# Layer 0 attention: retimed slots for next-batch projections, maxima and context transposes, shift rows and normalisation

A Trainium2 kernel in raw Bass, reviewed for correctness before it was run.

## The reference

~~~python
import numpy as np
import jax
import jax.numpy as jnp
def _softmax(x, axis=-1):
    return jax.nn.softmax(x, axis=axis)
def _gelu(x):
    return jax.nn.gelu(x, approximate=True)
def _silu(x):
    return jax.nn.silu(x)
def _sigmoid(x):
    return jax.nn.sigmoid(x)
def _layernorm(x, axis=-1, eps=1e-05):
    m = jnp.mean(x, axis=axis, keepdims=True)
    v = jnp.var(x, axis=axis, keepdims=True)
    return (x - m) / jnp.sqrt(v + eps)
def _scatter_add(tgt, idx, src, axis=0):
    return tgt.at[idx].add(src)
def _segment_sum(src, seg, n):
    return jax.ops.segment_sum(src, seg, n)
kernel_name = 'mk_prb_d2_jaxref_r8_b279f3'
def setup_inputs(seed: int=0):
    np.random.seed(seed)
    _w = jnp.asarray
    def _L0_attn_setup():
        import jax, jax.numpy as jnp
        import numpy as np
        EMBED_DIM = 128
        NUM_HEADS = 16
        HEAD_DIM = EMBED_DIM // NUM_HEADS
        key = jax.random.key(seed)
        k0, k1, k2, k3, k4 = jax.random.split(key, 5)
        B, S = (1, 512)
        scale = 1.0 / np.sqrt(EMBED_DIM)
        x = jax.random.normal(k0, (B, S, EMBED_DIM), dtype=jnp.float32)
        Wqkv = jax.random.normal(k1, (EMBED_DIM, 3 * EMBED_DIM), dtype=jnp.float32) * scale
        bqkv = jax.random.normal(k2, (3 * EMBED_DIM,), dtype=jnp.float32) * 0.02
        Wout = jax.random.normal(k3, (EMBED_DIM, EMBED_DIM), dtype=jnp.float32) * scale
        bout = jax.random.normal(k4, (EMBED_DIM,), dtype=jnp.float32) * 0.02
        return {'x': x, 'Wqkv': Wqkv, 'bqkv': bqkv, 'Wout': Wout, 'bout': bout}
    _L0_attn_in = _L0_attn_setup()
    def _L0_ffn_setup():
        import jax, jax.numpy as jnp
        import numpy as np
        TOP_K = 2
        key = jax.random.key(seed)
        k1, k2, k3 = jax.random.split(key, 3)
        B, S, D, E = (8, 256, 128, 8)
        x = jax.random.normal(k1, (B, S, D), dtype=jnp.float32)
        gate_w = jax.random.normal(k2, (E, D), dtype=jnp.float32) * (1.0 / np.sqrt(D))
        gate_b = jnp.zeros((E,), dtype=jnp.float32)
        expert_w = jax.random.normal(k3, (E, D, D), dtype=jnp.float32) * (1.0 / np.sqrt(D))
        expert_b = jnp.zeros((E, D), dtype=jnp.float32)
        return {'x': x, 'gate_w': gate_w, 'gate_b': gate_b, 'expert_w': expert_w, 'expert_b': expert_b}
    _L0_ffn_in = _L0_ffn_setup()
    def _L1_attn_setup():
        import jax, jax.numpy as jnp
        import numpy as np
        B, S, H = (2, 256, 128)
        NUM_HEADS = 16
        HEAD_DIM = H // NUM_HEADS
        key = jax.random.key(seed)
        ks = jax.random.split(key, 5)
        sc = 1.0 / np.sqrt(H)
        return {'hidden_states': jax.random.normal(ks[0], (B, S, H), jnp.float32), 'Wq': jax.random.normal(ks[1], (H, H), jnp.float32) * sc, 'bq': jnp.zeros((H,), jnp.float32), 'Wk': jax.random.normal(ks[2], (H, H), jnp.float32) * sc, 'bk': jnp.zeros((H,), jnp.float32), 'Wv': jax.random.normal(ks[3], (H, H), jnp.float32) * sc, 'bv': jnp.zeros((H,), jnp.float32), 'Wg': jax.random.normal(ks[4], (H, 1), jnp.float32) * sc, 'bg': jnp.zeros((1,), jnp.float32)}
    _L1_attn_in = _L1_attn_setup()
    def _L1_ffn_setup():
        import jax, jax.numpy as jnp
        import numpy as np
        H, F, E_SHARED, E_ROUTED, K = (128, 512, 1, 8, 2)
        def _expert(x, w_up, w_down):
            h = jax.nn.gelu(jnp.einsum('bsh,hf->bsf', x, w_up), approximate=False)
            return jnp.einsum('bsf,fh->bsh', h, w_down)
        key = jax.random.key(seed)
        ks = jax.random.split(key, 6)
        x = jax.random.normal(ks[0], (4, 256, H), dtype=jnp.float32)
        s = 0.02
        shared_up = jax.random.normal(ks[1], (E_SHARED, H, F), dtype=jnp.float32) * s
        shared_down = jax.random.normal(ks[2], (E_SHARED, F, H), dtype=jnp.float32) * s
        routed_up = jax.random.normal(ks[3], (E_ROUTED, H, F), dtype=jnp.float32) * s
        routed_down = jax.random.normal(ks[4], (E_ROUTED, F, H), dtype=jnp.float32) * s
        router_w = jax.random.normal(ks[5], (H, E_ROUTED), dtype=jnp.float32) * s
        return {'x': x, 'shared_up': shared_up, 'shared_down': shared_down, 'routed_up': routed_up, 'routed_down': routed_down, 'router_w': router_w}
    _L1_ffn_in = _L1_ffn_setup()
    _d = {'L0_attn_x': _L0_attn_in['x'], 'L0_attn_Wqkv': _L0_attn_in['Wqkv'], 'L0_attn_bqkv': _L0_attn_in['bqkv'], 'L0_attn_Wout': _L0_attn_in['Wout'], 'L0_attn_bout': _L0_attn_in['bout'], 'L0_ffn_gate_w': _L0_ffn_in['gate_w'], 'L0_ffn_gate_b': _L0_ffn_in['gate_b'], 'L0_ffn_expert_w': _L0_ffn_in['expert_w'], 'L0_ffn_expert_b': _L0_ffn_in['expert_b'], 'L1_attn_Wq': _L1_attn_in['Wq'], 'L1_attn_bq': _L1_attn_in['bq'], 'L1_attn_Wk': _L1_attn_in['Wk'], 'L1_attn_bk': _L1_attn_in['bk'], 'L1_attn_Wv': _L1_attn_in['Wv'], 'L1_attn_bv': _L1_attn_in['bv'], 'L1_attn_Wg': _L1_attn_in['Wg'], 'L1_attn_bg': _L1_attn_in['bg'], 'L1_ffn_shared_up': _L1_ffn_in['shared_up'], 'L1_ffn_shared_down': _L1_ffn_in['shared_down'], 'L1_ffn_routed_up': _L1_ffn_in['routed_up'], 'L1_ffn_routed_down': _L1_ffn_in['routed_down'], 'L1_ffn_router_w': _L1_ffn_in['router_w']}
    _x0 = _d['L0_attn_x']
    _d['L0_attn_x'] = jax.random.normal(jax.random.fold_in(jax.random.key(seed), 1), (8, 512, 128), dtype=_x0.dtype)
    del _x0
    return _d
def reference(L0_attn_x, L0_attn_Wqkv, L0_attn_bqkv, L0_attn_Wout, L0_attn_bout, L0_ffn_gate_w, L0_ffn_gate_b, L0_ffn_expert_w, L0_ffn_expert_b, L1_attn_Wq, L1_attn_bq, L1_attn_Wk, L1_attn_bk, L1_attn_Wv, L1_attn_bv, L1_attn_Wg, L1_attn_bg, L1_ffn_shared_up, L1_ffn_shared_down, L1_ffn_routed_up, L1_ffn_routed_down, L1_ffn_router_w):
    def _L0_attn_ref(x, Wqkv, bqkv, Wout, bout):
        import jax, jax.numpy as jnp
        import numpy as np
        EMBED_DIM = 128
        NUM_HEADS = 16
        HEAD_DIM = EMBED_DIM // NUM_HEADS
        B, S, E = x.shape
        H, D = (NUM_HEADS, HEAD_DIM)
        qkv = x @ Wqkv + bqkv
        qkv = qkv.reshape(B, S, 3, H, D)
        q, k, v = (qkv[:, :, 0], qkv[:, :, 1], qkv[:, :, 2])
        softmax_scale = 1.0 / np.sqrt(D)
        scores = jnp.einsum('bthd,bshd->bhts', q, k * softmax_scale)
        causal_mask = jnp.triu(jnp.full((S, S), -10000.0, dtype=scores.dtype), 1)
        scores = scores + causal_mask
        attention = jax.nn.softmax(scores, axis=-1)
        context = jnp.einsum('bhts,bshd->bthd', attention, v)
        out = context.reshape(B, S, E) @ Wout + bout
        return out
    def _L0_ffn_ref(x, gate_w, gate_b, expert_w, expert_b):
        import jax, jax.numpy as jnp
        import numpy as np
        TOP_K = 2
        gate = jnp.einsum('bsd,ed->bse', x, gate_w) + gate_b
        _, idx = jax.lax.top_k(gate, TOP_K)
        E = gate_w.shape[0]
        flat_idx = idx.reshape(-1)
        counts = jnp.zeros((E,), dtype=x.dtype).at[flat_idx].add(1.0)
        expert_out = jax.nn.relu(jnp.einsum('bsd,ehd->bseh', x, expert_w) + expert_b)
        total = flat_idx.size
        out = jnp.einsum('bseh,e->bsh', expert_out, counts) / total
        return out
    def _L1_attn_ref(hidden_states, Wq, bq, Wk, bk, Wv, bv, Wg, bg):
        import jax, jax.numpy as jnp
        import numpy as np
        B, S, H = (2, 256, 128)
        NUM_HEADS = 16
        HEAD_DIM = H // NUM_HEADS
        b, s, h = hidden_states.shape
        g = jax.nn.sigmoid(hidden_states @ Wg + bg)
        Z_I = g
        Z_J = jnp.swapaxes(g, 1, 2)
        res = (1.0 - Z_I) * jnp.maximum(1.0 - Z_I - Z_J, 0.0) + Z_I * jnp.minimum(1.0 - Z_I + Z_J, 1.0)
        idx = jnp.arange(s)
        abs_ij = jnp.abs(idx[:, None] - idx[None, :]).astype(hidden_states.dtype)
        base = jnp.asarray(s - 2, hidden_states.dtype)
        scope = jnp.power(base, 1.0 - g) + 2.0 - abs_ij
        scope = jnp.clip(scope, 1e-32, 1.0)
        penalties = res * scope
        log_pen = jnp.log(jnp.maximum(penalties, 1e-32))
        def split_heads(x):
            return x.reshape(b, s, NUM_HEADS, HEAD_DIM).transpose(0, 2, 1, 3)
        q = split_heads(hidden_states @ Wq + bq)
        k = split_heads(hidden_states @ Wk + bk)
        v = split_heads(hidden_states @ Wv + bv)
        scores = jnp.einsum('bhqd,bhkd->bhqk', q, k) / np.sqrt(HEAD_DIM)
        scores = scores + log_pen[:, None, :, :]
        probs = jax.nn.softmax(scores, axis=-1)
        ctx = jnp.einsum('bhqk,bhkd->bhqd', probs, v)
        ctx = ctx.transpose(0, 2, 1, 3).reshape(b, s, h)
        return ctx
    def _L1_ffn_ref(x, shared_up, shared_down, routed_up, routed_down, router_w):
        import jax, jax.numpy as jnp
        import numpy as np
        H, F, E_SHARED, E_ROUTED, K = (128, 512, 1, 8, 2)
        def _expert(x, w_up, w_down):
            h = jax.nn.gelu(jnp.einsum('bsh,hf->bsf', x, w_up), approximate=False)
            return jnp.einsum('bsf,fh->bsh', h, w_down)
        shared_out = jnp.zeros_like(x)
        for i in range(E_SHARED):
            shared_out = shared_out + _expert(x, shared_up[i], shared_down[i])
        probs = jax.nn.softmax(jnp.einsum('bsh,he->bse', x, router_w), axis=-1)
        top_k_prob, top_k_idx = jax.lax.top_k(probs, K)
        onehot = jax.nn.one_hot(top_k_idx, E_ROUTED, dtype=x.dtype)
        gates = jnp.einsum('bsk,bske->bse', top_k_prob, onehot)
        routed_out = jnp.zeros_like(x)
        for e in range(E_ROUTED):
            y = _expert(x, routed_up[e], routed_down[e])
            routed_out = routed_out + gates[..., e:e + 1] * y
        return shared_out + routed_out + x
    x = L0_attn_x
    xn = _layernorm(x, axis=-1)
    x = x + _L0_attn_ref(xn, L0_attn_Wqkv, L0_attn_bqkv, L0_attn_Wout, L0_attn_bout) + _L0_ffn_ref(xn, L0_ffn_gate_w, L0_ffn_gate_b, L0_ffn_expert_w, L0_ffn_expert_b)
    xn = _layernorm(x, axis=-1)
    x = x + _L1_attn_ref(xn, L1_attn_Wq, L1_attn_bq, L1_attn_Wk, L1_attn_bk, L1_attn_Wv, L1_attn_bv, L1_attn_Wg, L1_attn_bg) + _L1_ffn_ref(xn, L1_ffn_shared_up, L1_ffn_shared_down, L1_ffn_routed_up, L1_ffn_routed_down, L1_ffn_router_w)
    return x
_drawn_inputs = setup_inputs
def setup_inputs(seed=0):
    import zlib
    import numpy as np
    out = dict(_drawn_inputs(seed))
    spreads = {'L0_ffn_gate_b': (0.0, 0.282),
     'L0_ffn_expert_b': (0.0, 0.295),
     'L1_attn_bq': (0.0, 0.664),
     'L1_attn_bk': (0.0, 2.0),
     'L1_attn_bv': (0.0, 0.276)}
    factors = {'L1_ffn_routed_up': 8.0,
     'L1_ffn_routed_down': 8.0,
     'L1_ffn_router_w': 8.0,
     'L1_ffn_shared_up': 3.778,
     'L1_ffn_shared_down': 3.708}
    for name, (base, spread) in spreads.items():
        noise = np.random.default_rng([zlib.crc32(name.encode()), seed]).standard_normal(out[name].shape)
        drawn = base * np.exp(spread * noise) if base else spread * noise
        out[name] = jnp.asarray(drawn.astype(out[name].dtype))
    for name, factor in factors.items():
        out[name] = (out[name] * factor).astype(out[name].dtype)
    return out
~~~

## The kernel before

This version passed the check below.

Parts that the change does not touch are left out, as marked.

~~~python
from contextlib import ExitStack
import numpy as np
import concourse.bass as bass
from concourse import mybir
ALU = mybir.AluOpType
ACT = mybir.ActivationFunctionType
AX = mybir.AxisListType
F32 = mybir.dt.float32
BF16 = mybir.dt.bfloat16
F16 = mybir.dt.float16
P = 128
B, S, D = 8, 512, 128
NH, HD = 16, 8
NT = B * S // P
KB = S // P
NG, HG = 4, 4
UN = KB * HG
E = 8
F = 512
FC = F // P
EPS = 1e-5
KROWS = 72
SHIFT_ROW = 96
PRING = 16
LAG = (3, 6)
TOKENS = B * S
W_SCALE, H_SCALE = 64.0, 16.0
LOADS = 15 + 4
ON_DVE = (2, 6, 10, 14)
N_POOL = UN - len(ON_DVE)
SHIFT = ((4, 5), (3, 4))
NORM = (8, 10)
SPARE = (
    {"every": {2: "maxima", 7: "contexts"},
     "next": {(0, 10): "q", (0, 12): "k", (0, 14): "v"}},
    {"every": {1: "maxima", 9: "contexts"},
     "next": {(0, 7): "q", (0, 13): "k", (0, 15): "v", (1, 7): "gate", (1, 13): "gates",
              (2, 7): "penalty0", (2, 13): "penalty1", (3, 7): "penalty2", (3, 13): "penalty3"}},
)
SCALAR_NEXT = (
    {(0, 5): "xb", (0, 11): "q", (0, 12): "q_hi", (0, 13): "k", (0, 14): "k_hi", (0, 15): "q_mid", (1, 0): "k_mid"},
    {(0, 5): "xb", (0, 8): "q", (0, 9): "q_hi", (0, 13): "q_mid", (0, 14): "k", (0, 15): "k_hi", (1, 2): "k_mid",
     (1, 8): "gate", (1, 12): "reach", (1, 14): "gates",
     (1, 15): "u0", (2, 0): "t0", (2, 1): "s0", (2, 8): "raw0", (2, 5): "u1", (2, 6): "t1", (2, 7): "s1", (2, 14): "raw1",
     (2, 11): "u2", (2, 12): "t2", (2, 13): "s2", (3, 8): "raw2", (3, 2): "u3", (3, 3): "t3", (3, 5): "s3",
     (3, 14): "raw3"},
)
VECTOR_NEXT = (
    {(0, 13): "q_res", (0, 15): "k_res", (1, 0): "v", (1, 1): "q_lo", (1, 2): "k_lo"},
    {(0, 12): "q_res", (0, 14): "q_lo", (1, 0): "v", (1, 1): "k_res", (1, 4): "k_lo", (1, 9): "gate",
     (2, 2): "sum0", (2, 3): "product0", (2, 8): "sum1", (2, 9): "product1",
     (2, 14): "sum2", (2, 15): "product2", (3, 8): "sum3", (3, 9): "product3", (3, 15): "put0"},
)
SPARE_LAST = ({(0, 14): "counts", (1, 10): "weights0", (1, 12): "weights1"}, {})
SCALAR_LAST = ({(1, 11): "weights0", (1, 13): "weights1"}, {(2, 3): "exponentials"})
VECTOR_LAST = (
    {(0, 1): "best", (0, 6): "second", (0, 10): "mask", (1, 0): "shares"},
    {(2, 1): "shifted", (2, 5): "softmax", (2, 9): "best", (2, 13): "second", (3, 1): "gates"},
)
class Chain:
    def __init__(self, eng, sem):
        self.eng, self.sem, self.base, self.k = eng, sem, 0, 0
    def link(self, ins):
        self.k += 1
        ins.then_inc(self.sem, 1)
        self.eng.wait_ge(self.sem, self.base + self.k)
    def start(self, base):
        self.base, self.k = base, 0
    def fill(self, per):
        assert self.k <= per, self.k
        if self.k < per:
            self.eng.sem_inc(self.sem, per - self.k)
def program(nc, io, out):
    ctx = ExitStack()
    with ctx:
        def sb(name, shape, dt=F32):
            return ctx.enter_context(nc.sbuf_tensor(name, shape, dt))
        def sem(name):
            return ctx.enter_context(nc.semaphore(name))
        x = sb("x", [P, NT, D])
        xnT = sb("xnT", [P, TOKENS])
        big = sb("big", [P, 16 * S])
        context = big[:, 0:NT * D].rearrange("p (t d) -> p t d", t=NT)
        penalty = big[:, 0:KB * S].rearrange("p (k q) -> p k q", k=KB)
        penalty_raw = big[:, KB * S:2 * KB * S].rearrange("p (k q) -> p k q", k=KB)
        qst = sb("qst", [P, NG, HG * S], BF16)
        kst = sb("kst", [P, NG, HG * S], BF16)
        probs = sb("probs", [P, PRING, S])
        parts = sb("parts", [P, 6, S], BF16)
        qk_f = sb("qk_f", [P, 2, S])
        qk_r = sb("qk_r", [P, 2, S])
        vexp = sb("vexp", [P, NG, KB, HG, 32])
        vtok = sb("vtok", [P, KB, NH, HD])
        xb = sb("xb", [P, S])
        av_s = sb("av_s", [P, S])
        mx = sb("mx", [P, NG, UN])
        mrow = sb("mrow", [UN, NG, 2, P], BF16)
        wproj = sb("wproj", [P, 2, 3, D])
        wraw = big[:, 6144:6144 + 2 * 3 * D].rearrange("p (l t n) -> p l t n", l=2, t=3)
        wout = sb("wout", [P, D])
        bqk = sb("bqk", [P, 2, 2])
        bv = sb("bv", [P, 2, D])
        bo = sb("bo", [P, 1])
        ident = sb("ident", [P, P])
        ident16 = sb("ident16", [P, P], F16)
        mask_q = sb("mask_q", [P, P], F16)
        mask_k = sb("mask_k", [P, P], F16)
        ones = sb("ones", [P, P])
        dist = sb("dist", [P, 2 * S - P])
        disti = big[:, 7168:7168 + 2 * S - P].bitcast(mybir.dt.int32)
        w_raw = sb("w_raw", [P, 2, 2, F])
        stats = sb("stats", [P, NT, 6])
        lnw = sb("lnw", [P, 5, NT])
        pw = sb("pw", [P, 4, S])
        xn = probs[:, 0:NT * D // S, :].rearrange("p s (t d) -> p (s t) d", t=KB)
        xts = [pw[:, 2 + i, :].rearrange("p (t d) -> p t d", t=KB) for i in range(2)]
        xsplit = sb("xsplit", [P, 2, TOKENS], F16)
        w_split = big[:, 4096:6144].bitcast(F16).rearrange("p (s i f) -> p s i f", s=2, i=4)
        wgate = sb("wgate", [P, 2, E])
        bgate = sb("bgate", [P, E])
        eidx = sb("eidx", [P, E])
        eidx_i = sb("eidx_i", [P, E], mybir.dt.int32)
        gt = sb("gt", [P, 4, NT, E])
        gs = sb("gs", [P, 4, NT])
        cnt = sb("cnt", [P, E])
        ew = big[:, 4096:5120].rearrange("p (e d) -> p e d", e=E)
        ewT = big[:, 5120:6144].rearrange("p (e d) -> p e d", e=E)
        eb = sb("eb", [P, E])
        nb = sb("nb", [P, E])
        bsum = sb("bsum", [P, 1])
        rec = sb("rec", [P, KB, HG])
        ctx_t = sb("ctx_t", [P, KB, HG, HD])
        wg = sb("wg", [P, 1])
        bg = sb("bg", [P, 1])
        nbg = sb("nbg", [P, 1])
        zc = sb("zc", [P, 7, KB])
        lnbase = sb("lnbase", [P, 1])
        zrow = big[:, 6144:6144 + S]
        banks = [ctx.enter_context(nc.psum_tensor(f"bank{i}", [P, S], F32)) for i in range(8)]
        mxb, scb = (banks[0:2], banks[0:3]), (banks[2:5], banks[3:5])
        avb, m0 = banks[5:7], banks[7]
        scratch = nc.dram_tensor("qk_parts", [6, P, S], BF16, kind="Internal")
        d_x, d_w, d_out = sem("d_x"), sem("d_w"), sem("d_out")
        consts = sem("consts")
        cleared = sem("cleared")
        wready = sem("wready")
        ch = {n: sem(f"chain_{n}") for n in ("vector", "scalar", "gpsimd")}
        var_ok = [sem(f"var_ok{l}") for l in (0, 1)]
        std_ok = [sem(f"std_ok{l}") for l in (0, 1)]
        xn_ok = [sem(f"xn_ok{l}") for l in (0, 1)]
        tr_ok = [sem(f"tr_ok{l}") for l in (0, 1)]
        xts_ok = [sem(f"xts_ok{l}") for l in (0, 1)]
        xnT_ok = [sem(f"xnT_ok{l}") for l in (0, 1)]
        logits_ok = [sem(f"logits_ok{l}") for l in (0, 1)]
        gates_chain = sem("gates_chain")
        logits_out, g_sub, g_exp, mask_ok, cnt_ps, cnt_ok, ewT_ps, ewT_ok = (
            sem(n) for n in ("logits_out", "g_sub", "g_exp", "mask_ok", "cnt_ps", "cnt_ok", "ewT_ps", "ewT_ok"))
        A = []
        for l in (0, 1):
            names = ("stacked0 stacked1 stacked2 stacked3 shift0 shift1 shift2 shift3 spilled xb_ok "
                     "qk_ps q_used k_used hi_ok res_ok mid_ok lo_ok v_ps v_ok vexp_ok "
                     "mx_ps mx_ok mt_ps mhi_ok mrow_ok reach_ok sc_ps exp_ok pen_v pen_p av_ps "
                     "av_s_ok avt_ps norm_ok zc_ps ze_ok zc_ok zr_ps zr_ok penx_ok penq_ok "
                     "pent_ps penraw_ok pen_ok").split()
            A.append({n: sem(f"{n}_{l}") for n in names})
        ctile_ok, ct_ps, ctT_ok, op_ps, acc0_ok, ff_ps, acc_ok, yT_ps, x1_ok = (
            sem(n) for n in ("ctile_ok", "ct_ps", "ctT_ok", "op_ps", "acc0_ok", "ff_ps", "acc_ok", "yT_ps", "x1_ok"))
        w_in = [sem("w_in0"), sem("w_in1")]
        w_hi_ok, w_lo_ok, x_hi_ok, x_lo_ok = (sem(n) for n in ("w_hi_ok", "w_lo_ok", "x_hi_ok", "x_lo_ok"))
        up_ps, hid_ok, h_hi_ok, h_lo_ok, dn_ps, add_ok = (
            sem(n) for n in ("up_ps", "hid_ok", "h_hi_ok", "h_lo_ok", "dn_ps", "add_ok"))
        block = ctx.enter_context(nc.Block())
        def n_slot(u):
            return u % PRING
        def ring_bank(ring, g, u):
            return ring[(UN * g + u) % len(ring)]
        def ring_last(ring, g, u):
            i = UN * g + u
            return len(ring) if i >= len(ring) or len(ring) == 2 else (1, 4, 4)[i]
        def over_batches(eng, body):
            body(0, True, False)
            with eng.Fori(1, B - 1) as b:
                body(b, False, False)
            body(B - 1, False, True)
        def unit_key(u):
            return u // HG, u % HG
        def unit_query(u):
            return u // KB, u % KB
        hidden = [probs[:, i * FC:(i + 1) * FC, :] for i in range(2)]
        h_split = [big[:, i * 2048:(i + 1) * 2048].bitcast(F16).rearrange("p (s c q) -> p s c q", s=2, c=FC)
                   for i in range(2)]
        @block.sync
        def _(sp):
            for c in range(4):
                sp.dma_start(x[:, c * 8:(c + 1) * 8, :],
                             io["x"].rearrange("b s d -> (b s) d").rearrange("(t p) d -> p t d", p=P)[:, c * 8:(c + 1) * 8, :]
                             ).then_inc(d_x, 16)
            def expert_load(e):
                if e >= 2:
                    sp.wait_ge(w_lo_ok, 2 * (e - 1))
                up = io["shared_up"][0] if e == 0 else io["routed_up"][e - 1]
                dn = io["shared_down"][0] if e == 0 else io["routed_down"][e - 1]
                sp.dma_start(w_raw[:, e % 2, 0, :], up).then_inc(w_in[e % 2], 16)
                sp.dma_start(w_raw[:, e % 2, 1, :].rearrange("p (c h) -> p c h", c=FC),
                             dn.rearrange("(c p) h -> p c h", p=P)).then_inc(w_in[e % 2], 16)
            for e in range(2):
                expert_load(e)
            sp.wait_ge(cleared, 3)
            for l in (0, 1):
                a = A[l]
                def spill(b):
                    if not (isinstance(b, int) and b == 0):
                        for g in range(NG):
                            sp.wait_ge(a[f"stacked{g}"], 96 * b)
                    sp.wait_ge(a["lo_ok"], 2 * b + 2)
                    sp.dma_start(scratch.ap().rearrange("s p q -> p s q"), parts[:, :, :]).then_inc(a["spilled"], 16)
                    sp.wait_ge(a["spilled"], 16 * b + 16)
                def stack(g):
                    for so in range(3):
                        rows = slice(24 * so, 24 * so + 24)
                        q_src = bass.AP(tensor=scratch.ap().tensor, offset=so * P * S + g * HG * S,
                                        ap=[[0, 3], [NH * S, HD], [1, HG * S]])
                        k_src = bass.AP(tensor=scratch.ap().tensor, offset=3 * P * S + g * HG * S,
                                        ap=[[P * S, 3], [NH * S, HD], [1, HG * S]])
                        sp.dma_start(qst[rows, g, :], q_src).then_inc(a[f"stacked{g}"], 16)
                        sp.dma_start(kst[rows, g, :], k_src).then_inc(a[f"stacked{g}"], 16)
                def shift(G, g):
                    sp.wait_ge(a["mrow_ok"], G + 1)
                    for r in range(2):
                        sp.dma_start(qst[SHIFT_ROW + r:SHIFT_ROW + r + 1, g, :], mrow[0:UN, g, r, :]
                                     ).then_inc(a[f"shift{g}"], 16)
                spill(0)
                for g in range(NG):
                    stack(g)
                shift(0, 0)
                def body(b, first, last):
                    for g in range(NG):
                        G = 4 * b + g
                        if not (first if g == 0 else last):
                            if g == 1:
                                spill(b + 1)
                            sp.wait_ge(a["sc_ps"], UN * G)
                            stack((g - 1) % NG)
                        if not (last and g == NG - 1):
                            shift(G + 1, (g + 1) % NG)
                over_batches(sp, body)
            for e in range(2, E + 1):
                expert_load(e)
            for b in range(B):
# ... lines 250 to 253 left out
        def _(pool):
# ... lines 255 to 287 left out
            def body(b, first, last):
                for g in range(NG):
                    G = 4 * b + g
# ... lines 291 to 301 left out
        def _(act):
# ... lines 303 to 344 left out
            def attention_scalar(l):
                a = A[l]
                def prepare(b, what):
                    if what == "xb":
                        nc.scalar.activation(xb[:, :], xnT[:, bass.ds(b * S, S)], ACT.Copy).then_inc(a["xb_ok"], 1)
                        return
                    t = 0 if what[0] == "q" else 1
                    if what in ("q", "k"):
                        act.wait_ge(a["qk_ps"], 2 * b + t + 1)
                        nc.scalar.activation(qk_f[:, t, :], m0[:, :], ACT.Identity, bias=bqk[:, l, t:t + 1],
                                             scale=(1.0, HD ** -0.5)[t]).then_inc(a[what + "_used"], 1)
                    elif what in ("q_hi", "k_hi"):
                        act.wait_ge(a[what[0] + "_used"], b + 1)
                        nc.scalar.activation(parts[:, 3 * t, :], qk_f[:, t, :], ACT.Copy).then_inc(a["hi_ok"], 1)
                    elif what in ("q_mid", "k_mid"):
                        act.wait_ge(a["res_ok"], 2 * b + t + 1)
                        nc.scalar.activation(parts[:, 3 * t + 1, :], qk_r[:, t, :], ACT.Copy).then_inc(a["mid_ok"], 1)
# ... lines 362 to 405 left out
                act.wait_ge(xnT_ok[l], 1)
                for what in ("xb", "q", "q_hi", "k", "k_hi", "q_mid", "k_mid"):
                    prepare(0, what)
                normalise_rest(l)
# ... lines 410 to 439 left out
                def body(b, first, last):
                    for g in range(NG):
                        G = 4 * b + g
                        for u in range(UN):
# ... lines 444 to 448 left out
                            nc.scalar.activation(probs[:, n_slot(u), lo:S], ring_bank(scb[l], g, u)[:, 0:S - lo], ACT.Exp
                                                 ).then_inc(a["exp_ok"], 1)
                            if u == SHIFT[l][0] and not (last and g == NG - 1):
                                shift_hi(G + 1, (g + 1) % NG)
                            if u == lag + 1 and not (first and g == 0):
# ... lines 454 to 461 left out
                            what = SCALAR_NEXT[l].get((g, u))
                            if what == "xb":
                                act.wait_ge(a["v_ps"], b + 1)
                                if l == 1:
                                    act.wait_ge(a["zc_ps"], b + 1)
                            if what == "q_hi":
                                act.wait_ge(a["spilled"], 16 * (b + 1))
                            if what:
# ... lines 470 to 510 left out
        def _(dve):
# ... lines 512 to 595 left out
            def attention_vector(l):
                a = A[l]
                lag = LAG[l]
                def prepare(b, what):
                    t = 0 if what[0] == "q" else 1
                    if what in ("q_res", "k_res"):
                        dve.wait_ge(a["hi_ok"], 2 * b + t + 1)
                        vec.tensor_tensor(qk_r[:, t, :], qk_f[:, t, :], parts[:, 3 * t, :], ALU.subtract
                                          ).then_inc(a["res_ok"], 1)
                    elif what in ("q_lo", "k_lo"):
                        dve.wait_ge(a["mid_ok"], 2 * b + t + 1)
                        vec.tensor_tensor(parts[:, 3 * t + 2, :], qk_r[:, t, :], parts[:, 3 * t + 1, :], ALU.subtract
# ... lines 608 to 634 left out
                    elif what[:-1] == "put":
# ... lines 636 to 641 left out
                        vec.tensor_scalar(penalty[:, kb, :], penalty_raw[:, kb, :], 1e-32, None, ALU.max
                                          ).then_inc(a["pen_ok"], 1)
                def maxima(n, G, g, u):
                    j, qb = unit_query(u)
                    width = (qb + 1) * P if l == 0 else S
# ... lines 647 to 671 left out
                activations(l, 0, 0)
                for what in ("q_res", "k_res", "q_lo", "k_lo", "v"):
                    prepare(0, what)
                normalise_rest(l)
# ... lines 676 to 678 left out
                for G in range(2):
                    for u in range(UN):
                        maxima(UN * G + u, G, G, u)
                        if l == 1 and u % 8 == 7:
                            i = (UN * G + u) // 8
# ... lines 684 to 691 left out
                def body(b, first, last):
                    chain.start(start + per * b)
                    for g in range(NG):
                        G = 4 * b + g
                        for u in range(UN):
                            if not (last and g >= 2):
                                if u == 0 and not (first and g < 2):
                                    dve.wait_ge(a["mt_ps"], G - 1)
                                maxima(UN * (G + 2) + u, G + 2, (g + 2) % NG, u)
                            if l == 1:
                                v = u - 1
# ... lines 703 to 707 left out
                            if l == 1 and g == 0 and 0 < u < KB and not first:
                                prepare(b, f"put{u}")
                            if u == SHIFT[l][1] and not (last and g == NG - 1):
                                shift_mid(G + 1, (g + 1) % NG)
                            if u == NORM[l] and not (first and g == 0):
                                tail_to(G, (g - 1) % NG, b if g else b - 1)
                            if last:
# ... lines 715 to 810 left out
        def _(pe):
# ... lines 812 to 833 left out
            def attention_tensor(l):
# ... lines 835 to 837 left out
                def spare(what, b):
# ... lines 839 to 842 left out
                    if what in ("q", "k"):
                        t = 0 if what == "q" else 1
                        mm(m0[:, :], wproj[:, l, t, :], xb[:, :], start=True, stop=True).then_inc(a["qk_ps"], 1)
                        spare_last[0] = (a[what + "_used"], b + 1)
                    elif what == "v":
                        for kb in range(KB):
                            last = mm(m0[:, kb * P:(kb + 1) * P], xb[:, kb * P:(kb + 1) * P], wproj[:, l, 2, :],
                                      start=True, stop=True)
                        last.then_inc(a["v_ps"], 1)
                        spare_last[0] = (a["v_ok"], b + 1)
                    elif what == "gate":
                        for kb in range(KB):
                            last = mm(m0[:, kb:kb + 1], xb[:, kb * P:(kb + 1) * P], wg[:, :], start=True, stop=True)
                        last.then_inc(a["zc_ps"], 1)
                        spare_last[0] = (a["ze_ok"], b + 1)
# ... lines 858 to 953 left out
                def body(b, first, last):
                    if not first:
                        spare_last[0] = (a["norm_ok"], NG * b - 1) if l == 0 else (a["penraw_ok"], KB * (b + 1))
                    for g in range(NG):
                        G = 4 * b + g
                        for u in range(UN):
# ... lines 960 to 975 left out
                            elif not (first and g == 0):
                                weigh(n - lag, G - 1, (g - 1) % NG, UN + u - lag)
                            every = SPARE[l]["every"].get(u)
                            if every == "maxima" and not (last and g == NG - 1):
                                turn_maxima(G + 1, (g + 1) % NG)
                            if every == "contexts" and not (first and g == 0):
                                turn_context(G)
                            if (g, u) in SPARE[l]["next"] and not last:
                                spare(SPARE[l]["next"][g, u], b + 1)
                            if (g, u) in SPARE_LAST[l] and last:
                                spare(SPARE_LAST[l][g, u], b)
# ... lines 987 to 1039 left out
            HALVES = ((0, 0), (0, 1), (1, 0))
# ... lines 1041 to 1074 left out
_ARGS = {
# ... lines 1076 to 1081 left out
def kernel(**inputs):
# ... lines 1083 to 1086 left out
    for short, name in _ARGS.items():
        a = np.ascontiguousarray(inputs[name])
        arrays["in_" + short] = a
        io[short] = nc.dram_tensor("in_" + short, a.shape, mybir.dt.from_np(a.dtype), kind="ExternalInput").ap()
    out = nc.dram_tensor("out", (B, S, D), F32, kind="ExternalOutput").ap()
# ... lines 1092 to 1095 left out
~~~

## The change

The change moves layer 0's preparation of the next batch (activation copy, q and k projections, their three-way bf16 splits, and v) to earlier units of group 0. The spill to DRAM and the restacking can then finish well before group 2 needs the new stacks. The transpose of the row maxima and the shift split also move earlier in each group. The context transpose and its normalisation move later, which leaves the shared PSUM bank `m0` free for q and k. Layer 1 keeps its timetable.

~~~diff
--- before.py
+++ after.py
@@ -27,27 +27,27 @@
 W_SCALE, H_SCALE = 64.0, 16.0
 LOADS = 15 + 4
 ON_DVE = (2, 6, 10, 14)
 N_POOL = UN - len(ON_DVE)
-SHIFT = ((4, 5), (3, 4))
-NORM = (8, 10)
+SHIFT = ((2, 3), (3, 4))
+NORM = (11, 10)
 SPARE = (
-    {"every": {2: "maxima", 7: "contexts"},
-     "next": {(0, 10): "q", (0, 12): "k", (0, 14): "v"}},
+    {"every": {1: "maxima", 9: "contexts"},
+     "next": {(0, 4): "q", (0, 6): "k", (0, 13): "v"}},
     {"every": {1: "maxima", 9: "contexts"},
      "next": {(0, 7): "q", (0, 13): "k", (0, 15): "v", (1, 7): "gate", (1, 13): "gates",
               (2, 7): "penalty0", (2, 13): "penalty1", (3, 7): "penalty2", (3, 13): "penalty3"}},
 )
 SCALAR_NEXT = (
-    {(0, 5): "xb", (0, 11): "q", (0, 12): "q_hi", (0, 13): "k", (0, 14): "k_hi", (0, 15): "q_mid", (1, 0): "k_mid"},
+    {(0, 1): "xb", (0, 5): "q", (0, 6): "q_hi", (0, 7): "k", (0, 8): "k_hi", (0, 9): "q_mid", (0, 10): "k_mid"},
     {(0, 5): "xb", (0, 8): "q", (0, 9): "q_hi", (0, 13): "q_mid", (0, 14): "k", (0, 15): "k_hi", (1, 2): "k_mid",
      (1, 8): "gate", (1, 12): "reach", (1, 14): "gates",
      (1, 15): "u0", (2, 0): "t0", (2, 1): "s0", (2, 8): "raw0", (2, 5): "u1", (2, 6): "t1", (2, 7): "s1", (2, 14): "raw1",
      (2, 11): "u2", (2, 12): "t2", (2, 13): "s2", (3, 8): "raw2", (3, 2): "u3", (3, 3): "t3", (3, 5): "s3",
      (3, 14): "raw3"},
 )
 VECTOR_NEXT = (
-    {(0, 13): "q_res", (0, 15): "k_res", (1, 0): "v", (1, 1): "q_lo", (1, 2): "k_lo"},
+    {(0, 7): "q_res", (0, 9): "k_res", (0, 10): "q_lo", (0, 12): "k_lo", (0, 15): "v"},
     {(0, 12): "q_res", (0, 14): "q_lo", (1, 0): "v", (1, 1): "k_res", (1, 4): "k_lo", (1, 9): "gate",
      (2, 2): "sum0", (2, 3): "product0", (2, 8): "sum1", (2, 9): "product1",
      (2, 14): "sum2", (2, 15): "product2", (3, 8): "sum3", (3, 9): "product3", (3, 15): "put0"},
 )
~~~

## The check

The check is the build for the chip, then a run in the instruction-level simulator with its race detector on. The run must end, and the outputs must be finite and agree with the reference within bounds. The ways it can end:

A. it passes
B. a data race: two accesses to the same memory (SBUF, PSUM or DRAM) that nothing orders, a PSUM bank conflict among them
C. a semaphore race: a wait that different increments can meet, or an increment or clear that is not ordered with a wait and can change what the wait sees
D. deadlock or hang: instructions wait on each other for ever, whether the build finds the cycle, the simulator stops, or the run times out
E. NaN or inf turns up in an output or on the way
F. wrong values: finite, but they differ from the reference by more than the check allows
G. a read of memory that was never written or still holds another tile's data, or an access out of bounds
H. the build refuses the kernel: no space, an operand or instruction that the hardware rules do not allow, or a check of the builder such as low-precision accumulation
I. the chip stops the program with an error

## The review, before the run

The edit touches only timetables, so the risk lies in cross-engine order. Each engine walks the same (g, u) grid in program order. `m0` is shared by every "spare" job through `spare_last`, which names the consumer that must finish before the next job writes. The rule is therefore that the next spare on PE must not sit at a unit before the previous consumer's unit. DVE's `maxima(UN * (G + 2) + u, ...)` at unit u comes before its other work in that unit. It needs a matmul that PE appears to issue in the same unit; that PE code is not shown.

**Ordinary batches, group 0.**
- Maxima transpose: PE u=1, Scalar hi at 2, Vector mid at 3. The next spare is q at 4. Safe.
- xb: Scalar at u=1 waits `v_ps >= b + 1`, so the previous batch's reads of `xb` are over. q at PE 4 comes later. Safe.
- q: PE 4, Scalar 5. k: PE 6, Scalar 7. Contexts follow at PE 9. Safe.
- Contexts: PE 9, Vector `NORM` at 11. v follows at PE 13. Safe.
- v: PE (0,13), Vector (0,15). The next maxima transpose is at (1,1). Safe.

**Split chain.** q_hi at Scalar 6 feeds q_res at Vector 7, and k_hi at 8 feeds k_res at 9. q_mid at 9 and k_mid at 10 wait on those residuals; q_lo at 10 and k_lo at 12 wait on the mids. The q-before-k order is kept for `hi_ok`, `res_ok`, `mid_ok` and `lo_ok`, so waits of the form `2 * b + t + 1` still mean the right tensor.

**parts and scratch.** `act.wait_ge(a["spilled"], 16 * (b + 1))` still precedes q_hi, and the mids and los follow it. `spill` still waits for all four `stacked` counts at 96 per batch. `lo_ok` now arrives earlier, which only helps.

**Loop carry.** The last spare of a trip is still the context transpose in group 3. `(a["norm_ok"], NG * b - 1)` is therefore still right at entry.

**vtok.** v is written at (0,15) instead of (1,0). The reader on Scalar is not shown, but the old position also needed an explicit wait there. Nothing else on DVE changes body, so its chain count per trip holds.

**mrow and shift rows.** The shift DMA still waits `mrow_ok`. The earlier positions keep the order transpose, hi, mid, DMA.

**Last batch.** Here the unchanged tables meet the new ones.
- `SPARE_LAST[0]` is `{(0, 14): "counts", (1, 10): "weights0", (1, 12): "weights1"}`.
- counts at (0,14) follows `NORM` at (0,11) and mask at (0,10). Safe. Its consumer, shares at (1,0), precedes the maxima transpose at (1,1). Safe.
- weights0 at PE (1,10) follows the context transpose, now at (1,9). Its `m0` consumer is `tail_to` on Vector, moved by `NORM = (11, 10)` to (1,11). Before the change these were transpose 7, `NORM` 8, weights0 10.

With numbers, b=7, g=1, G=29. At (1,10) PE has issued maxima matmuls through unit 31·16+10 = 506, so `mx_ps` is 507. It then waits for `norm_ok` to reach 29.

Vector increments that at (1,11), but its first work there is maxima unit 507, because `not (last and g >= 2)` holds at g=1. That wait needs `mx_ps` at 508, from the matmul PE would issue at (1,11), behind its own wait. Neither moves. Scalar stops for unit 11's scores, and the rest follow.

Only two things could break the cycle. PE might issue maxima at least one unit ahead, but no visible line suggests it. Or weights0 might skip the `spare_last` wait, in which case it would overwrite `m0` while the contexts are still unread. This is the place that deserves least trust.

**Numerics, shapes and space.** No operand, shape, dtype or arithmetic changes.

Chances: A 15%, B 5%, C 2%, D 74%, E 1%, F 1%, G 1%, H 1%, I 0%.

Forecast: D

## The result

The version deadlocked.

~~~text
DeadlockException: Deadlock detected!
simulate(): machine quiescent with 54 timeline(s) still parked — deadlock:
  core 0 I-10104: parked on DeviceAcquire { device: Engine { engine: PE, component: WAIT_STAGE }, role: OTHER, parts: DeviceParts { mask: 65535, mode: 0 } }
  core 0 I-10104: parked on SemWait { wait: SyncWait { sync_type: semaphore, id: 165, ant_name: Some("norm_ok_0"), wait_mode: sem_ge_imm, wait_value: Some(29), wait_reg: None }, receive_overhead_ns: 29 }
  core 0 I-10105: parked on DeviceAcquire { device: Engine { engine: PE, component: WAIT_STAGE }, role: OTHER, parts: DeviceParts { mask: 65535, mode: 0 } }
  core 0 I-10106: parked on DeviceAcquire { device: Engine { engine: PE, component: WAIT_STAGE }, role: OTHER, parts: DeviceParts { mask: 65535, mode: 0 } }
  core 0 I-10107: parked on DeviceAcquire { device: Engine { engine: PE, component: WAIT_STAGE }, role: OTHER, parts: DeviceParts { mask: 65535, mode: 0 } }
  core 0 I-10109: parked on DeviceAcquire { device: Engine { engine: PE, component: WAIT_STAGE }, role: OTHER, parts: DeviceParts { mask: 65535, mode: 0 } }
  core 0 I-10110: parked on DeviceAcquire { device: Engine { engine: PE, component: WAIT_STAGE }, role: OTHER, parts: DeviceParts { mask: 65535, mode: 0 } }
  core 0 I-10112: parked on DeviceAcquire { device: Engine { engine: PE, component: WAIT_STAGE }, role: OTHER, parts: DeviceParts { mask: 65535, mode: 0 } }
  core 0 I-10113: parked on DeviceAcquire { device: Engine { engine: PE, component: WAIT_STAGE }, role: OTHER, parts: DeviceParts { mask: 65535, mode: 0 } }
  core 0 I-10126: parked on DeviceAcquire { device: Engine { engine: PE, component: ISSUE_QUEUE }, role: OTHER, parts: DeviceParts { mask: 65535, mode: 0 } }
  core 0 I-18
~~~

## The repair

A later version passed the same check. Against the failing version:

~~~diff
--- before.py
+++ after.py
@@ -45,20 +45,20 @@
      (2, 11): "u2", (2, 12): "t2", (2, 13): "s2", (3, 8): "raw2", (3, 2): "u3", (3, 3): "t3", (3, 5): "s3",
      (3, 14): "raw3"},
 )
 VECTOR_NEXT = (
     {(0, 7): "q_res", (0, 9): "k_res", (0, 10): "q_lo", (0, 12): "k_lo", (0, 15): "v"},
     {(0, 12): "q_res", (0, 14): "q_lo", (1, 0): "v", (1, 1): "k_res", (1, 4): "k_lo", (1, 9): "gate",
      (2, 2): "sum0", (2, 3): "product0", (2, 8): "sum1", (2, 9): "product1",
      (2, 14): "sum2", (2, 15): "product2", (3, 8): "sum3", (3, 9): "product3", (3, 15): "put0"},
 )
-SPARE_LAST = ({(0, 14): "counts", (1, 10): "weights0", (1, 12): "weights1"}, {})
-SCALAR_LAST = ({(1, 11): "weights0", (1, 13): "weights1"}, {(2, 3): "exponentials"})
+SPARE_LAST = ({(0, 14): "counts", (1, 12): "weights0", (1, 14): "weights1"}, {})
+SCALAR_LAST = ({(1, 13): "weights0", (1, 15): "weights1"}, {(2, 3): "exponentials"})
 VECTOR_LAST = (
     {(0, 1): "best", (0, 6): "second", (0, 10): "mask", (1, 0): "shares"},
     {(2, 1): "shifted", (2, 5): "softmax", (2, 9): "best", (2, 13): "second", (3, 1): "gates"},
 )
 class Chain:
     def __init__(self, eng, sem):
         self.eng, self.sem, self.base, self.k = eng, sem, 0, 0
     def link(self, ins):
         self.k += 1
~~~

## Why

The fault is that one timetable moved past an unchanged one. `NORM = (11, 10)` moved layer 0's normalisation from unit 8 to unit 11. `SPARE_LAST` still placed `weights0` at (1, 10) on PE. Both touch bank `m0`, and `spare_last` makes each spare job wait for the consumer of the job before it.

**Which wait it is.** The message shows a PE instruction parked on `norm_ok_0` with `wait_value: Some(29)`. The entry line `spare_last[0] = (a["norm_ok"], NG * b - 1)` shows that the tail called in group G brings the count to G. So 29 = 4·7 + 1, which is batch 7, group 1, the last batch. In that group PE transposes the contexts at unit 9, and the next spare is `weights0` at unit 10. The remaining PE entries shown are parked on `WAIT_STAGE` or `ISSUE_QUEUE`, which fits a queue behind that wait.

**Code order, in batch 7, group 1.**
1. PE, unit 9: context transpose into `m0`.
2. PE, unit 10: `spare("weights0", b)`, which waits for `norm_ok` to reach 29. This is the waiter.
3. PE, unit 11: scores and, as inferred, the maxima matmul of unit 16·31 + 11 = 507.
4. Vector, unit 11: first `maxima(UN * (G + 2) + u, ...)`, also number 507, because `not (last and g >= 2)` holds at g = 1.
5. Vector, unit 11, later: `tail_to(G, ...)`, which gives the 29th increment. This is the holder.

PE at step 2 waits for step 5. Step 5 stands behind step 4 on Vector. Step 4 needs step 3, which stands behind step 2 on PE. Before the change the sequence was transpose at 7, normalisation at 8, `weights0` at 10, so no cycle existed.

**Why only the last batch.** `SPARE_LAST` is used only under `last`. In the other batches no spare job follows the contexts at unit 9 until v at (0, 13) or the next maxima transpose at unit 1 of the following group. Both come after Vector's unit 11.

**The repair.** Moving `weights0` to (1, 12) removes the cycle. PE now issues units 10 and 11 before it waits, Vector can reach its tail at unit 11, and the wait is met. This cures the order: the wait protecting `m0` is kept, and no check is bypassed.

`weights1` had to leave (1, 12), since a dict holds one entry per key. It moves to (1, 14). The `SCALAR_LAST` moves to 13 and 15 keep Scalar's evacuations one unit behind PE. Whether the old Scalar positions would also have hung or only stalled is not run.

The repair leaves `SHIFT`, `NORM`, `SPARE`, `SCALAR_NEXT` and `VECTOR_NEXT` as the change set them, and it passes. The retimed q, k, v and split entries are therefore not the fault.

**Not settled.** The tool text is cut off, so Vector's parked instruction is not visible. The PE lines that issue maxima are left out. The hang, and the pass after a two-unit move on PE and Scalar, together show that Vector's tail depended, directly or through another engine, on PE work at or after unit 10. That this work is maxima 507 is inferred from Vector's code order.

## On a chip

It would hang on a chip too: the waits are the kernel's own semaphores, and no timing can satisfy a cycle of them. The Trainium skill's "Debugging Trainium Hangs" lists unsatisfiable semaphore waits as a cause of hangs, and its page on TensorE says matmuls stay in program order, so PE could not run the later units first. A chip run of this version is not shown.

## The review in hindsight

The review was right in letter, place and number. The deciding step was to check the unchanged table against the moved ones under "Last batch": transpose 9, normalisation 11, `weights0` 10. It then predicted "It then waits for `norm_ok` to reach 29", which is the value the tool printed.

It also did what separates a stall from a deadlock. It found what Vector must do first in unit 11 (`maxima` for unit 507) and asked whether PE could supply it. It marked the missing PE lines as the assumption the verdict hung on.

One suspicion was closed on code that is not shown. On `vtok` it says "the old position also needed an explicit wait there", which is an inference that no visible line shows. The repaired version keeps v at (0, 15) and passes, so nothing came of it.

## What to carry to other kernels

When jobs on several engines are placed by timetables and share one bank, a moved consumer must be checked against every producer that may follow it, including tables that apply only to the first or last trip. Write the slots of one group in a row: producer, consumer, next producer. If the next producer waits for the consumer but has the earlier slot, look for work that the first engine issues behind that wait and that the consumer's engine needs before the consumer; if there is any, the two wait on each other for ever.
